# A change to a kernel

A Trainium2 kernel in raw Bass. Each change is traced through the code before it is run; then its result is given, and at the end why.

## The inputs

From the reference program:

~~~python
kernel_name = 'mk_seq_preln_d1_jaxref_r4_4ca510'
~~~

The reference program's inputs, by name, type and shape:

~~~text
L0_attn_hidden_states: float32 [2, 2048, 256]
L0_attn_w_qkv: float32 [768, 256]
L0_attn_b_qkv: float32 [768]
L0_ffn_ln1_w: float32 [256]
L0_ffn_ln1_b: float32 [256]
L0_ffn_ln2_w: float32 [256]
L0_ffn_ln2_b: float32 [256]
L0_ffn_conv_w: float32 [256, 1, 3]
L0_ffn_attn_w: float32 [256, 768]
L0_ffn_proj_w: float32 [256, 256]
L0_ffn_router_w: float32 [256, 4]
L0_ffn_expert_wv: float32 [4, 256, 2048]
L0_ffn_expert_proj: float32 [4, 1024, 256]
~~~

## The kernel

This version passes the check below. Parts that the changes do not touch are left out, as marked.

~~~python
import concourse.bass as bass
from concourse import mybir
from contextlib import ExitStack
FP32 = mybir.dt.float32
BF16 = mybir.dt.bfloat16
FP32R = mybir.dt.float32r
ALU = mybir.AluOpType
ACT = mybir.ActivationFunctionType
AX = mybir.AxisListType
B = 2
T = 2048
C = 256
P = 128
NT = T // P
CH = C // P
H = 16
D = C // H
HG = 4
NG = H // HG
QC = 512
NC = T // QC
TC = QC // P
VW = D + 1
NP = 12
HD = 32
ONES2 = 1.0019378662109375
E4 = 4
F = 4 * C
NE = B * NT + E4 - 1
# ... lines 30 to 33 left out
R_MAX = 3 * D
N = B * NT
class Phase:
    def __init__(self, nc, ctx, tag):
# ... lines 38 to 43 stand in the diff
    def __init__(self, nc, ctx):
        ph = Phase(nc, ctx, "N")
        self.st = ph.sb("st", [P, N, 6], FP32)
        self.mv = ph.sb("mv", [P, N, 2], FP32)
        self.ve = ph.sb("ve", [P, 2, N], FP32)
        self.sd = ph.sb("sd", [P, 2, N], FP32)
        self.rs = ph.sb("rs", [P, 2, N], FP32)
        self.nb = ph.sb("nb", [P, N], FP32)
        self.IDF = ph.sb("IDF", [P, P], FP32)
        self.summed = ph.sem("summed")
        self.var_ready = ph.sem("var_ready")
        self.sd_ready = ph.sem("sd_ready")
        self.loaded = ph.sem("loaded")
        self.x_stored = ph.sem("x_stored")
        self.stk_loaded = [ph.sem(f"stk_loaded{i}") for i in range(2)]
    def add_rows(self, dve, X, n):
        return dve.bn_stats(self.st[:, n, :], X[:, n, :])
    def sum_up(self, dve, b, last):
# ... lines 62 to 68 left out
        dve.tensor_scalar(self.ve[:, 0, t], self.mv[:, t, 1], EPS, None, ALU.add).then_inc(self.var_ready, 1)
        dve.tensor_scalar(self.ve[:, 1, t], self.mv[:, t, 1], 1.0 + EPS, EPS * EPS, ALU.mult, ALU.add).then_inc(self.var_ready, 1)
# ... lines 71 to 74 left out
    def invert(self, dve, b):
        t = slice(NT * b, NT * (b + 1))
        dve.wait_ge(self.sd_ready, b + 1)
        return dve.reciprocal(self.rs[:, :, t], self.sd[:, :, t])
class Projection:
    def __init__(self, nc, ctx):
        ph = Phase(nc, ctx, "PC")
        self.W = ph.ctx.enter_context(nc.sbuf_tensor("WPC", [P, CH, 3 * C], FP32, side="right"))
        self.RC = ph.ctx.enter_context(nc.sbuf_tensor("RCPC", [P, NT, 2, D], FP32, side="right"))
        self.RS = ph.ctx.enter_context(nc.sbuf_tensor("RSPC", [P, NT, 2, D], FP32, side="right"))
        self.LW = ph.ctx.enter_context(nc.sbuf_tensor("LWPC", [P, CH], FP32, side="right"))
        self.LB = ph.ctx.enter_context(nc.sbuf_tensor("LBPC", [P, CH], FP32, side="right"))
        self.CW = ph.ctx.enter_context(nc.sbuf_tensor("CWPC", [P, CH, 3], FP32, side="right"))
        self.N_CONST = 16 * 6
def local_phase(nc, PS, V, X, norm, later, src, w_dram, bias_c, bias_v, even_odd, identf, x_out):
    ctx = ExitStack()
    with ctx:
        ph = Phase(nc, ctx, "A")
        sb, sem = ph.sb, ph.sem
        G = N // TC
        R = 4
        NB = QC // HD
        W = sb("W", [P, CH, 3 * C], FP32)
        IDF = norm.IDF
        BC = sb("BC", [P, 2, CH], FP32)
        BV = sb("BV", [P, C], FP32)
        EO = sb("EO", [P, 2], FP32)
        BQ = sb("BQ", [P, CH], FP32)
        BK = sb("BK", [P, CH, 2], FP32)
        ZB = sb("ZB", [P, QC], BF16)
        st = sb("st", [P, N, 6], FP32)
        mv = sb("mv", [P, N, 2], FP32)
        ve = sb("ve", [P, N], FP32)
        sd = sb("sd", [P, N], FP32)
        rs = sb("rs", [P, N], FP32)
# ... lines 110 to 113 left out
        mx = sb("mx", [P, R * NB], FP32)
        sm = sb("sm", [P, R * NB, HD], FP32)
        pr = sb("pr", [P, 2, R, 2, 2 * CH, P // HD, HD], FP32)
        yT = sb("yT", [P, HG, D, P], FP32)
        rd = sb("rd", [P, 2, TC, HG], FP32)
        yo = sb("yo", [P, 4, HG, TC, D], FP32)
        pT = PS[:, 0, 0:C].rearrange("p (c t) -> p c t", c=CH)
        pQ = PS[:, 1, :]
        pV = PS[:, 2, 0:C]
        pO = PS[:, 3, :]
# ... lines 124 to 126 left out
        consts = sem("consts")
        rows = [sem(f"rows{k}") for k in range(G)]
        ones = sem("ones")
        dch = sem("dch")
# ... lines 131 to 133 left out
        hn_ready = sem("hn_ready")
# ... lines 135 to 140 left out
        s_done = sem("s_done")
# ... lines 142 to 144 left out
        pv_done = sem("pv_done")
        yt_ready = sem("yt_ready")
        y_done = sem("y_done")
        y_ready = sem("y_ready")
# ... lines 149 to 238 left out
            def link(ins):
                chain[0] += 1
                ins.then_inc(dch, 1)
                dve.wait_ge(dch, chain[0])
# ... lines 243 to 283 left out
            def results(u):
                dve.wait_ge(y_done, u + 1)
                o = pY[u % 2].rearrange("p (s j w) -> p s j w", s=TC, j=HG)
                link(dve.reciprocal(rd[:, u % 2, :, :], o[:, :, :, D]))
                if u >= 4:
                    dve.wait_ge(x_ready, u - 3)
                dve.tensor_tensor(yo[:, u % 4, :, :, :].rearrange("p j s d -> p s j d"), o[:, :, :, 0:D],
                                  rd[:, u % 2, :, :].unsqueeze(3).broadcast_to([P, TC, HG, D]), ALU.mult).then_inc(y_ready, 1)
# ... lines 292 to 328 left out
            def transposes(n):
                pe.wait_ge(hn_ready, n + 1)
                if n:
                    pe.wait_ge(ht_ready, n)
                if turned[0]:
                    pe.wait_ge(y_ready, turned[0])
                for c in range(CH):
                    last = pe.transpose(pT[:, c, :], hn[:, n % 4, c * P:(c + 1) * P], IDF[:, :])
                last.then_inc(tp_done, 1)
# ... lines 338 to 416 left out
def project_phase(nc, PS, V, X, norm, con, pt, stacks):
    ctx = ExitStack()
    with ctx:
        ph = Phase(nc, ctx, "PB")
        sb, sem = ph.sb, ph.sem
        W, RC, RS, LW, LB, CW = con.W, con.RC, con.RS, con.LW, con.LB, con.CW
        IDF, mv, rs = norm.IDF, norm.mv, norm.rs
# ... lines 424 to 430 left out
        pT = [PS[:, i, 0:CH * P].rearrange("p (c t) -> p c t", c=CH) for i in (0, 1)]
        pQ = [PS[:, i, :] for i in (2, 3)]
        pV = [PS[:, i, 0:C] for i in (4, 5)]
        pP = [PS[:, i, :].rearrange("p (n t) -> p n t", n=4) for i in (6, 7)]
        zeroed = sem("zeroed")
        dch = sem("dch")
        hn_ready = sem("hn_ready")
# ... lines 438 to 512 left out
            def link(ins):
                chain[0] += 1
                ins.then_inc(dch, 1)
                dve.wait_ge(dch, chain[0])
# ... lines 517 to 584 left out
        def _(pe):
            def transpose_rows(n):
                pe.wait_ge(hn_ready, n + 1)
# ... lines 588 to 592 left out
            def project(n):
                k, i = divmod(n, TC)
                pe.wait_ge(hc_ready, k + 1)
                if n >= 2:
                    pe.wait_ge(ro_ready, n - 1)
                    pe.wait_ge(v_ready, n - 1)
                def rows_of(c):
                    return hc[:, k % 2, c, i * P:(i + 1) * P]
                for c in range(CH):
                    pe.matmul(pQ[n % 2], rows_of(c), W[:, c, 0:2 * C], start=(c == 0), stop=(c == CH - 1))
                for c in range(CH):
                    last = pe.matmul(pV[n % 2], rows_of(c), W[:, c, 2 * C:3 * C], start=(c == 0), stop=(c == CH - 1))
                last.then_inc(qkv_done, 1)
# ... lines 606 to 612 left out
            pe.wait_ge(norm.loaded, con.N_CONST)
# ... lines 614 to 621 left out
def stack_loads(pt, stk, g, c):
    b, hg = divmod(g, NG)
    half, r0 = divmod(hg * HG * D, P)
    t = slice(c * QC, (c + 1) * QC)
    loads = []
    for n in range(len(PARTS_Q)):
        for a in range(2):
            part = (PARTS_Q, PARTS_K)[a][n]
            rows = pt[b, 4 * part + 2 * a + half, r0:r0 + HG * D, t].rearrange("(j x d) t -> x d j t", x=2, d=D)
            for x in range(2):
# ... lines 632 to 638 stand in the diff
        sb, sem = ph.sb, ph.sem
        GG = B * NG
        E = HG
        LEAD = 21
# ... lines 643 to 649 stand in the diff
            n = len(full) + TC
            return [diagonal.pop(0) if not full or i in places(n) else full.pop(0) for i in range(n)]
# ... lines 652 to 655 left out
        STEPS = [(c, kt, max(0, kt - TC * c) * P) for c in CHUNKS
                 for kt in spread(range(TC * c), range(TC * c, TC * (c + 1)), of_steps)]
        PAIRS = [(c, i, k, p) for c in CHUNKS
                 for i, k in spread([(i, k) for i in range(TC) for k in range(c)], [(i, c) for i in reversed(range(TC))], of_pairs)
                 for p in range(HG // 2)]
        NS = len(STEPS)
        assert len(PAIRS) == 2 * NS
        BEGIN = [min(s for s in range(NS) if STEPS[s][0] == c) for c in CHUNKS]
        LAST = [max(s for s in range(NS) if STEPS[s][0] == c) for c in CHUNKS]
        TAKEN = [max(n for n in range(2 * NS) if PAIRS[n][0] == c) // 2 - LEAD for c in CHUNKS]
        MROW = {t + 2: q for q, t in enumerate(TAKEN)}
        RESULT = {s + PVLAG + 2: q for q, s in enumerate(LAST)}
        def width(c, i, k):
            return min(QC, P * (TC * c + i + 1) - QC * k)
        def beside(s):
            items = []
            if 0 <= s + LEAD < NS * GG:
                g, r = divmod(s + LEAD, NS)
                items += [("scores", g, n) for n in (2 * r, 2 * r + 1)]
# ... lines 675 to 705 stand in the diff
        consts = sem("consts")
        masks = sem("masks")
# ... lines 708 to 714 stand in the diff
        nm_ready = sem("nm_ready")
        nmr_ready = sem("nmr_ready")
        m_loaded = sem("m_loaded")
# ... lines 718 to 726 stand in the diff
        @block.sync
        def _(sp):
            def background(s):
                g, r = divmod(s, NS)
                if r < STACKS and g + 1 < GG:
                    if r == 0 and g + 1 >= NPAR:
                        sp.wait_ge(s_done, E * NS * (g + 2 - NPAR))
                    sp.wait_ge(s_done, max(1, E * s))
                    loads = [load for c in range(NC) for load in stack_loads(pt, stk[(g + 1) % NPAR], g + 1, c)]
                    for dst, rows in loads[r * N_LOAD // STACKS:(r + 1) * N_LOAD // STACKS]:
                        sp.dma_start(dst, rows).then_inc(stk_loaded[(g + 1) % NPAR], 16)
                elif later:
# ... lines 739 to 744 stand in the diff
                sp.wait_ge(nmr_ready, n + 1)
                if g >= NPAR:
                    sp.wait_ge(s_done, E * NS * (g - NPAR + 1))
                if n:
                    sp.wait_ge(m_loaded, 64 * n)
                for e in range(HG):
# ... lines 751 to 788 stand in the diff
            act.wait_ge(masks, 3)
            for s in range(NS * GG + PVLAG + 2):
                for e in range(E):
                    if s < NS * GG:
                        off = STEPS[s % NS][2]
                        n = E * s + e
                        act.wait_ge(s_done, n + 1)
                        if n >= NP:
                            act.wait_ge(pv_done, (n - NP) // E + 1)
                        act.activation(PR[:, n % NP, off:QC], pS[n % 3][:, off:QC], ACT.Exp).then_inc(e_done, 1)
                    if e == 0:
                        g, r = divmod(s - PVLAG - 1, NS)
                        if r in LAST and g >= 0:
# ... lines 802 to 816 stand in the diff
                dve.wait_ge(m_put, n + 1)
# ... lines 818 to 848 stand in the diff
                dve.tensor_copy(HV[:, :, :].rearrange("p x t -> p (x t)"), OT[:, 0, 0:2 * P]).then_inc(masks, 1)
                dve.tensor_copy(MQ[:, :, :].rearrange("p x t -> p (x t)"), OT[:, 1, 0:2 * P]).then_inc(masks, 1)
                dve.tensor_copy(MK[:, :, :].rearrange("p x t -> p (x t)"), OT[:, 1, 2 * P:4 * P]).then_inc(masks, 1)
            for kind, g, m in order:
                n = place[kind, g, m]
                if (kind, g, m) == first_masked:
                    put_masks()
                if kind == "scores":
# ... lines 857 to 874 stand in the diff
                w = width(c, i, k)
                out = pM[n % 2]
# ... lines 877 to 880 left out
                if k == c:
# ... lines 882 to 884 left out
                        pe.matmul(out[:, x, w - P:w], HV[r, 0, :], MQ[r, 0, :], start=False, stop=False)
                    for x in range(2):
# ... lines 887 to 910 stand in the diff
                if heads[0] == 0 and r in BEGIN:
                    pe.wait_ge(m_loaded, 64 * (NC * g + CHUNKS.index(c) + 1))
                diagonal = kt >= TC * c
                for e in heads:
                    n = E * s + e
                    if n >= 3:
                        pe.wait_ge(e_done, n - 2)
                    rows = rows_of(e % 2, R_MAX + 1)
                    last = pe.matmul(pS[n % 3][:, off:QC], stk[g % NPAR][rows, 1, e // 2, kt * P:(kt + 1) * P],
                                     stk[g % NPAR][rows, 0, e // 2, c * QC + off:(c + 1) * QC], start=True, stop=not diagonal)
                    if not diagonal:
                        last.then_inc(s_done, 1)
                if diagonal:
                    for e in heads:
                        rows = rows_of(e % 2, P // 2)
                        pe.matmul(pS[(E * s + e) % 3][:, off:off + P // 2], HV[rows, 0, :], MK[rows, 0, 0:P // 2], start=False, stop=False)
                    for e in heads:
                        rows = rows_of(e % 2, P // 2)
                        pe.matmul(pS[(E * s + e) % 3][:, off:off + P], HV[rows, 1, :], MK[rows, 1, :], start=False, stop=True).then_inc(s_done, 1)
            def weigh(s, half):
                g, r = divmod(s, NS)
                b, hg = divmod(g, NG)
                c, kt, off = STEPS[r]
# ... lines 934 to 940 stand in the diff
                    cols = slice(off, QC)
                    if half:
                        return
                for j in range(HG):
                    last = pe.matmul(pO[HD * j:HD * j + VW, cols], V[:, NT * b + kt, HG * hg + j, :],
                                     PR[:, (E * s + j) % NP, cols], start=r in BEGIN, stop=r in LAST and half == 1)
                if half or r in BEGIN:
                    last.then_inc(pv_done, 1)
            for s in range(FIRST, END):
                if s == 0:
                    pe.wait_ge(ones_put, 16 * 2 * NPAR)
                    pe.wait_ge(zeroed, 1)
                    pe.matmul(pO, ZB[:, 0:P], ZB[:, :], start=True, stop=True)
                items = beside(s)
# ... lines 955 to 967 left out
                if late and not begins:
                    weigh(s - PVLAG, 1)
                for t in items[2:]:
# ... lines 971 to 977 stand in the diff
        sb, sem = ph.sb, ph.sem
# ... lines 979 to 1008 stand in the diff
        var_ready = sem("var_ready")
        sd_ready = sem("sd_ready")
        hn_ready = sem("hn_ready")
        res_ready = sem("res_ready")
# ... lines 1013 to 1015 left out
        l_ready = sem("l_ready")
        stored = sem("stored")
# ... lines 1018 to 1033 stand in the diff
                sp.wait_ge(res_ready, TC * (k + 1))
                sp.dma_start(rows_out[:, t, :], HR[:, t, :]).then_inc(stored, 16)
# ... lines 1036 to 1051 stand in the diff
                    act.wait_ge(var_ready, k + 1)
# ... lines 1053 to 1064 stand in the diff
                    act.wait_ge(h_done, m + 1)
                    if m >= NR:
                        act.wait_ge(l_done, m - NR + 1)
                    for c in range(CH):
                        last = act.activation(hT[:, m % NR, c, :], pH[m % 2][:, c, :], ACT.Identity,
                                              scale=mem.LNW[:, c:c + 1], bias=mem.LNB[:, c:c + 1])
                    last.then_inc(hT_ready, 1)
        @block.vector
        def _(dve):
            chain = [0]
            def link(ins):
                chain[0] += 1
# ... lines 1077 to 1089 stand in the diff
                    for n in range(s - TC, s):
                        last = dve.bn_aggr(mv[:, n, :], st[:, n, :])
                    link(last)
                    dve.tensor_scalar(ve[:, t], mv[:, t, 1], EPS, None, ALU.add).then_inc(var_ready, 1)
                m = s - TC - 1
                if m >= 0 and m % TC == 0:
                    t = slice(m, m + TC)
# ... lines 1097 to 1122 stand in the diff
                if m >= 2:
                    pe.wait_ge(hT_ready, m - 1)
                for c in range(CH):
                    last = pe.transpose(pH[m % 2][:, c, :], H2[:, m, c * P:(c + 1) * P], mem.IDF[:, :])
                last.then_inc(h_done, 1)
            def route(m):
                pe.wait_ge(hT_ready, m + 1)
# ... lines 1130 to 1141 stand in the diff
                    route(n - BACK - LAG)
def expert_phase(nc, PS, mem, wp, rows, out):
    ctx = ExitStack()
    with ctx:
        ph = Phase(nc, ctx, "D")
        sb, sem = ph.sb, ph.sem
        LG, WL = mem.LG, mem.WV
# ... lines 1149 to 1164 left out
        base = sb("base", [P, E4], FP32)
# ... lines 1166 to 1168 left out
        place = sb("place", [P, N], FP32)
# ... lines 1170 to 1174 left out
        dst = sb("dst", [P, NE], mybir.dt.uint32)
# ... lines 1176 to 1186 left out
        yo = sb("yo", [P, 2, C], FP32)
# ... lines 1188 to 1198 left out
        dch = sem("dch")
# ... lines 1200 to 1222 left out
        o_stored = mem.o_stored
# ... lines 1224 to 1279 left out
            def link(ins):
                chain[0] += 1
                ins.then_inc(dch, 1)
                dve.wait_ge(dch, chain[0])
# ... lines 1284 to 1344 left out
            def y_out(j):
                dve.wait_ge(d_done, j + 1)
                if j >= 2:
                    dve.wait_ge(o_stored[j % 2], 16 * (j // 2))
                dve.tensor_tensor(yo[:, j % 2, :], pD, xs[:, j % NX, C:2 * C], ALU.add).then_inc(yo_ready, 1)
# ... lines 1350 to 1364 left out
        def _(pe):
            pe.wait_ge(mem.loaded, 16 * mem.n_loads)
            pe.wait_ge(oh_ready, 1)
            pe.matmul(pA, mem.LOWER[:, :], oh2, start=True, stop=True)
            pe.matmul(pB, mem.ONE[:, :], oh2, start=True, stop=True).then_inc(cnt_done, 1)
# ... lines 1370 to 1374 left out
            def rows_in(j):
                pe.wait_ge(xs_loaded[j % NX], 16 * (j // NX + 1))
                if j:
                    pe.wait_ge(xt_ready, j)
                for c in range(CH):
                    last = pe.transpose(pX[:, c, :], xs[:, j % NX, c * P:(c + 1) * P], mem.IDF[:, :])
                last.then_inc(x_tr, 1)
# ... lines 1382 to 1408 left out
            def down(j, e):
                pe.wait_ge(ut_ready, j + 1)
                if j == 0:
                    pe.wait_ge(wp_loaded, 16 * E4)
# ... lines 1413 to 1421 left out
            for j in range(NE):
                e = pe.value_load(eid[0:1, j:j + 1], min_val=0, max_val=E4 - 1)
                up(j, e)
                if j + 1 < NE:
                    rows_in(j + 1)
                if j:
                    down(j - 1, before)
                hidden(j)
# ... lines 1430 to 1475 stand in the diff
            later = [(con.W[:, :, :], wB), (con.RC[:, :, :, :], ropec), (con.RS[:, :, :, :], ropes),
                     (con.LW[:, :], ln1w), (con.LB[:, :], ln1b), (con.CW[:, :, :], cw)]
# ... lines 1478 to 1492 stand in the diff
    import concourse.bacc as bacc
    from concourse.bass_utils import run_bass_kernel_spmd as run
    def lay(name):
        return np.ascontiguousarray(inputs[name])
    def halves(w):
# ... lines 1498 to 1528 left out
    arrays.update({
# ... lines 1530 to 1536 left out
        "tiles": np.arange(NE, dtype=np.float32)[None],
        "one": np.ones((P, P), np.float32),
        "iota": np.ascontiguousarray(np.broadcast_to(np.arange(P, dtype=np.float32)[None], (P, P))),
        "row": np.arange(P, dtype=np.float32)[:, None].copy(),
    })
# ... lines 1542 to 1549 stand in the diff
    res = run(nc, [{k + "_dram": a for k, a in arrays.items()}], core_ids=[0])
    return res.results[0]["out_dram"].reshape(B, T, C)
~~~

## The check

Each version is built for the chip and then run in the instruction-level simulator with its race detector on. The run must end, and the outputs must be finite and agree with the reference within bounds. A version can fail by a data race, a semaphore race, a deadlock, NaN or inf, wrong values, a read of memory that it has not written, or a refusal by the build. The simulator fills memory that was never written with NaN and refuses most reads of bytes that still belong to an earlier tile.

## Change 1, to the kernel above

~~~diff
--- before.py
+++ after.py
@@ -38,6 +38,8 @@
         self.nc, self.ctx, self.tag = nc, ctx, tag
     def sb(self, name, shape, dt):
         return self.ctx.enter_context(self.nc.sbuf_tensor(name + self.tag, shape, dt))
+    def right(self, name, shape, dt):
+        return self.ctx.enter_context(self.nc.sbuf_tensor(name + self.tag, shape, dt, side="right"))
     def sem(self, name):
         return self.ctx.enter_context(self.nc.semaphore(name + self.tag))
 class Norm:
@@ -632,7 +634,50 @@
                 r = R_BASE[x] + n * D
                 loads.append((stk[:, :, :, :].bitcast(FP32)[r:r + D, a, :, t], rows[x]))
     return loads
-def attend_causal(nc, PS, V, norm, stk0, pt, mask_q, mask_k, identb, halves, y_out, early):
+class Results:
+    def __init__(self, nc, ctx, V, dram):
+        ph = Phase(nc, ctx, "Y")
+        self.N = B * NG * NC
+        self.CHUNKS = [2, 0, 3, 1]
+        self.dram = dram
+        self.OT = ph.right("OT", [P, 2, QC], FP32)
+        self.DEN = ph.right("DEN", [P, 2, QC], FP32)
+        self.YT = [V[:, NT * b:NT * (b + 1), :, :].rearrange("p n h w -> p (n h w)")[:, 0:CH * T].rearrange("p (c t) -> p c t", c=CH)
+                   for b in range(B)]
+        self.ready = ph.sem("ready")
+        self.den_free = ph.sem("den_free")
+        self.den_put = ph.sem("den_put")
+        self.inverted = ph.sem("inverted")
+        self.stored = [ph.sem(f"stored{i}") for i in range(2)]
+        self.loaded = [[ph.sem(f"loaded{b}{c}") for c in range(NC)] for b in range(B)]
+    def spread(self, sp, n):
+        sp.wait_ge(self.ready, n + 1)
+        sp.wait_ge(self.den_free, n)
+        for j in range(HG):
+            sp.dma_start(self.DEN[HD * j:HD * j + D, n % 2, :],
+                         self.OT[HD * j + D:HD * j + VW, n % 2, :].unsqueeze(1).broadcast_to([1, D, QC])).then_inc(self.den_put, 16)
+    def invert(self, dve, n):
+        dve.wait_ge(self.den_put, 64 * (n + 1))
+        dve.reciprocal(self.DEN[:, n % 2, :], self.DEN[:, n % 2, :]).then_inc(self.inverted, 1)
+    def scale(self, pool, n):
+        pool.wait_ge(self.inverted, n + 1)
+        pool.tensor_tensor(self.OT[:, n % 2, :], self.OT[:, n % 2, :], self.DEN[:, n % 2, :], ALU.mult).then_inc(self.den_free, 1)
+    def store(self, sp, n):
+        g, q = divmod(n, NC)
+        b, hg = divmod(g, NG)
+        c = self.CHUNKS[q]
+        half, r0 = divmod(hg * HG * D, P)
+        sp.wait_ge(self.den_free, n + 2)
+        for j in range(HG):
+            sp.dma_start(self.dram[b, half, r0 + D * j:r0 + D * (j + 1), c * QC:(c + 1) * QC],
+                         self.OT[HD * j:HD * j + D, n % 2, :]).then_inc(self.stored[n % 2], 16)
+    def wait_stored(self, sp, n):
+        for i in range(2):
+            sp.wait_ge(self.stored[i], 64 * ((n - i + 1) // 2))
+    def load(self, sp, b, f, c):
+        t = slice(c * QC, (c + 1) * QC)
+        sp.dma_start(self.YT[b][:, f, t], self.dram[b, f, :, t]).then_inc(self.loaded[b][c], 16)
+def attend_causal(nc, PS, V, norm, mem, res, stk0, pt, mask_q, mask_k, identb, halves, early):
     ctx = ExitStack()
     with ctx:
         ph = Phase(nc, ctx, "TB")
@@ -643,7 +688,7 @@
         PVLAG = 2
         STACKS = 16
         NPAR = 2
-        NY = 4
+        PAST = 7
         CHUNKS = [2, 0, 3, 1]
         def spread(full, diagonal, places):
             full, diagonal = list(full), list(diagonal)
@@ -675,31 +720,36 @@
             for base in range(s // NS * NS - NS, s // NS * NS + 3 * NS, NS):
                 if 0 <= base < NS * GG and s - base in MROW:
                     items.append(("maxima", base // NS, MROW[s - base]))
-                if 0 <= base < NS * GG and s - base in RESULT:
-                    items.append(("results", base // NS, RESULT[s - base]))
             return items
+        def results_of(s):
+            return [(base // NS, RESULT[s - base]) for base in range(s // NS * NS - NS, s // NS * NS + NS, NS)
+                    if 0 <= base < NS * GG and s - base in RESULT]
         def masked(kind, g, m):
             return kind == "scores" and PAIRS[m][0] == PAIRS[m][2]
-        FIRST, END = -LEAD, NS * GG + PVLAG + 4
+        FIRST, END = -LEAD, NS * GG + PVLAG + 2
         order = [item for s in range(FIRST, END) for item in beside(s)]
         place = {item: n for n, item in enumerate(order)}
+        n_taken = [sum(kind == "scores" for kind, _, _ in order[:n]) for n in range(len(order) + 1)]
+        inverses = {}
+        for s in range(NS * GG):
+            for g, q in results_of(s):
+                near = [item for d in range(2, PAST - 1) for item in beside(s + d) if item[0] == "scores"]
+                if near:
+                    inverses[min(near, key=lambda item: width(*PAIRS[item[2]][:3]))] = NC * g + q
+        n_turned = [n - n_taken[n] for n in range(len(order) + 1)]
         stk = [stk0, sb("stk1", [P, 2, HG // 2, T], FP32R)]
         stk32 = [t[:, :, :, :].bitcast(FP32) for t in stk]
         PR = sb("PR", [P, NP, QC], FP32)
-        OT = sb("OT", [P, 2, QC], FP32)
-        YO = sb("YO", [P, NY, TC, HG * D], FP32)
-        IDF = norm.IDF
+        OT, DEN = res.OT, res.DEN
         IDB = sb("IDB", [P, P], BF16)
         HV = sb("HV", [P, 2, P], FP32R)
         MQ = sb("MQ", [P, 2, P], FP32R)
         MK = sb("MK", [P, 2, P], FP32R)
         ZB = sb("ZB", [P, QC], BF16)
-        ON = sb("ON", [1, QC], FP32)
+        ON = PR[0:1, 0, :]
         mx = sb("mx", [P, 2, HG, TC, NC], FP32)
-        mm = sb("mm", [P, HG, TC], FP32)
         nmb = sb("nmb", [P, 2, HG * TC], BF16)
         nmr = sb("nmr", [HG * TC, 2, P], FP32)
-        rden = sb("rden", [P, TC, HG], FP32)
         pM = [PS[:, 2 * i:2 * i + 2, :] for i in range(2)]
         pS = [PS[:, i, :] for i in (4, 5, 6)]
         pO = PS[:, 7, :]
@@ -708,7 +758,6 @@
         zeroed = sem("zeroed")
         on_ready = sem("on_ready")
         ones_put = sem("ones_put")
-        dch = sem("dch")
         stk_loaded = norm.stk_loaded
         m_put = sem("m_put")
         m_got = sem("m_got")
@@ -718,9 +767,6 @@
         s_done = sem("s_done")
         e_done = sem("e_done")
         pv_done = sem("pv_done")
-        ot_ready = sem("ot_ready")
-        y_ready = sem("y_ready")
-        y_stored = [sem(f"y_stored{i}") for i in range(NY)]
         early_done = sem("early_done")
         N_LOAD = 2 * 2 * len(PARTS_Q) * NC
         block = ctx.enter_context(nc.Block())
@@ -739,6 +785,12 @@
                     sp.wait_ge(s_done, E * s)
                     dst, rows = later.pop(0)
                     sp.dma_start(dst, rows).then_inc(early_done, 16)
+                elif constants:
+                    sp.wait_ge(s_done, E * s)
+                    dst, rows = constants.pop(0)
+                    sp.dma_start(dst, rows).then_inc(mem.loaded, 16)
+                elif g > NG and halves_ahead:
+                    values_ahead(s)
             def maxima(g, q):
                 n = NC * g + q
                 c = CHUNKS[q]
@@ -751,38 +803,44 @@
                     r = R_BASE[e % 2] + R_MAX
                     sp.dma_start(stk32[g % NPAR][r:r + 1, 0, e // 2, c * QC:(c + 1) * QC],
                                  nmr[TC * e:TC * (e + 1), n % 2, :]).then_inc(m_loaded, 16)
-            def results(g, q):
-                n = NC * g + q
-                sp.wait_ge(y_ready, n + 1)
-                sp.dma_start(y_out(g // NG, g % NG, CHUNKS[q]), YO[:, n % NY, :, :]).then_inc(y_stored[n % NY], 16)
+            def values_ahead(s):
+                sp.wait_ge(pv_done, NS * NG)
+                res.wait_stored(sp, NC * NG)
+                sp.wait_ge(s_done, E * s)
+                res.load(sp, 0, *halves_ahead.pop(0))
             sp.dma_start(IDB[:, :], identb).then_inc(consts, 16)
             sp.dma_start(OT[:, 0, 0:2 * P].rearrange("p (x t) -> p x t", x=2), halves).then_inc(consts, 16)
             sp.dma_start(OT[:, 1, 0:2 * P].rearrange("p (x t) -> p x t", x=2), mask_q).then_inc(consts, 16)
             sp.dma_start(OT[:, 1, 2 * P:4 * P].rearrange("p (x t) -> p x t", x=2), mask_k).then_inc(consts, 16)
             later = list(early)
             n_early = len(later)
+            constants = list(mem.loads)
+            halves_ahead = [(f, c) for c in range(NC) for f in range(CH)]
             for s in range(FIRST, END):
                 for kind, g, q in beside(s):
                     if kind == "maxima":
                         maxima(g, q)
-                    if kind == "results":
-                        results(g, q)
+                for g, q in results_of(s):
+                    res.spread(sp, NC * g + q)
+                for g, q in results_of(s - PAST):
+                    res.store(sp, NC * g + q)
                 if 0 <= s < NS * GG:
                     background(s)
             sp.wait_ge(early_done, 16 * n_early)
-            for i in range(NY):
-                sp.wait_ge(y_stored[i], 16 * (NC * GG // NY))
         @block.gpsimd
         def _(pool):
             pool.memset(ZB[:, :], 0.0).then_inc(zeroed, 1)
-            pool.memset(ON[:, :], 1.0).then_inc(on_ready, 1)
+            pool.memset(ON, 1.0).then_inc(on_ready, 1)
+            pool.memset(DEN[:, :, :], 1.0).then_inc(res.den_free, 1)
             pool.wait_ge(on_ready, 1)
             for g in range(NPAR):
                 for x in range(2):
                     r = R_BASE[x] + R_MAX
                     pool.dma_start(stk32[g][r:r + 1, 1, :, :].rearrange("o p (n q) -> o (p n) q", q=QC),
-                                   ON[:, :].unsqueeze(1).broadcast_to([1, HG // 2 * NC, QC])).then_inc(ones_put, 16)
+                                   ON.unsqueeze(1).broadcast_to([1, HG // 2 * NC, QC])).then_inc(ones_put, 16)
             pool.wait_ge(ones_put, 16 * 2 * NPAR)
+            for n in range(res.N - 1):
+                res.scale(pool, n)
         @block.scalar
         def _(act):
             act.wait_ge(zeroed, 1)
@@ -802,15 +860,10 @@
                             n = NC * g + LAST.index(r)
                             act.wait_ge(pv_done, NS * g + r + 1)
                             if n >= 2:
-                                act.wait_ge(m_got, place["results", (n - 2) // NC, (n - 2) % NC] + 1)
-                            act.activation(OT[:, n % 2, :], pO, ACT.Copy).then_inc(ot_ready, 1)
+                                act.wait_ge(res.stored[n % 2], 64 * (n // 2))
+                            act.activation(OT[:, n % 2, :], pO, ACT.Copy).then_inc(res.ready, 1)
         @block.vector
         def _(dve):
-            chain = [0]
-            def link(ins):
-                chain[0] += 1
-                ins.then_inc(dch, 1)
-                dve.wait_ge(dch, chain[0])
             def take_scores(g, m, n):
                 c, i, k, p = PAIRS[m]
                 q = NC * g + CHUNKS.index(c)
@@ -818,31 +871,17 @@
                 dve.reduce_max(mx[:, q % 2, 2 * p:2 * p + 2, i, k], pM[n % 2][:, :, 0:width(c, i, k)], AX.X).then_inc(m_got, 1)
             def maxima(g, c, n):
                 q = NC * g + CHUNKS.index(c)
-                dve.wait_ge(m_got, n)
-                link(dve.reduce_max(mm[:, :, :], mx[:, q % 2, :, :, 0:c + 1], AX.X))
-                dve.tensor_scalar(nmb[:, q % 2, :], mm[:, :, :].rearrange("p j i -> p (j i)"), -1.0, None, ALU.mult)\
-                   .then_inc(nm_ready, 1)
-                dve.wait_ge(nm_ready, q + 1)
+                dve.wait_ge(m_got, n_taken[n])
+                if q >= 2:
+                    dve.wait_ge(nmr_ready, q - 1)
+                dve.reduce_max(nmb[:, q % 2, :], mx[:, q % 2, :, :, 0:c + 1].rearrange("p j i k -> p (j i) k"), AX.X).then_inc(nm_ready, 1)
             def take_maxima(g, q, n):
                 q = NC * g + q
                 dve.wait_ge(m_put, n + 1)
                 if q >= 2:
                     dve.wait_ge(m_loaded, 64 * (q - 1))
-                dve.tensor_copy(nmr[:, q % 2, :], pM[n % 2][:, 0, :].bitcast(BF16)[0:HG * TC, 0:P]).then_inc(nmr_ready, 1)
-                dve.wait_ge(nmr_ready, q + 1)
-                dve.sem_inc(m_got, 1)
-            def take_results(g, q, n):
-                q = NC * g + q
-                dve.wait_ge(m_put, n + 1)
-                x = pM[n % 2][:, 0, :].rearrange("p (i j w) -> p i j w", i=TC, j=HG)
-                link(dve.reciprocal(rden[:, :, :], x[:, :, :, D]))
-                if q >= NY:
-                    dve.wait_ge(y_stored[q % NY], 16 * (q // NY))
-                yo = YO[:, q % NY, :, :]
-                dve.tensor_tensor(yo.rearrange("p i (j d) -> p i j d", j=HG), x[:, :, :, 0:D],
-                                  rden[:, :, :].unsqueeze(3).broadcast_to([P, TC, HG, D]), ALU.mult).then_inc(y_ready, 1)
-                dve.wait_ge(y_ready, q + 1)
-                dve.sem_inc(m_got, 1)
+                dve.tensor_scalar(nmr[:, q % 2, :], pM[n % 2][:, 0, :].bitcast(BF16)[0:HG * TC, 0:P], -1.0, None, ALU.mult)\
+                   .then_inc(nmr_ready, 1)
             first_masked = next(item for item in order if masked(*item))
             def put_masks():
                 dve.wait_ge(consts, 64)
@@ -857,18 +896,24 @@
                     take_scores(g, m, n)
                     if m + 1 == 2 * NS or PAIRS[m + 1][0] != PAIRS[m][0]:
                         maxima(g, PAIRS[m][0], n + 1)
-                elif kind == "maxima":
+                else:
                     take_maxima(g, m, n)
-                else:
-                    take_results(g, m, n)
+                if (kind, g, m) in inverses:
+                    res.invert(dve, inverses[kind, g, m])
+            for n in range(len(inverses), res.N - 1):
+                res.invert(dve, n)
         @block.tensor
         def _(pe):
             def rows_of(x, n):
                 return slice(R_BASE[x], R_BASE[x] + n)
+            def banks_free(n):
+                if n >= 2 and order[n - 2][0] == "scores":
+                    pe.wait_ge(m_got, n_taken[n - 1])
+                elif n >= 2:
+                    pe.wait_ge(nmr_ready, n_turned[n - 1])
             def score_max(g, m, n):
                 c, i, k, p = PAIRS[m]
-                if n >= 2:
-                    pe.wait_ge(m_got, n - 1)
+                banks_free(n)
                 if m == 0:
                     pe.wait_ge(stk_loaded[g % NPAR], 16 * N_LOAD * (g // NPAR + 1))
                 qt = TC * c + i
@@ -887,24 +932,18 @@
                         r = rows_of(x, P // 2)
                         last = pe.matmul(out[:, x, w - P // 2:w], HV[r, 1, :], MQ[r, 1, P // 2:P], start=False, stop=True)
                 last.then_inc(m_put, 1)
-            def transposes(kind, g, q, n):
+            def turn_maxima(g, q, n):
                 q = NC * g + q
-                pe.wait_ge(m_got, n - 1)
-                if kind == "maxima":
-                    pe.wait_ge(nm_ready, q + 1)
-                    pe.wait_ge(consts, 64)
-                    last = pe.transpose(pM[n % 2][:, 0, :].bitcast(BF16)[0:HG * TC, 0:P], nmb[:, q % 2, :], IDB[:, :])
-                else:
-                    pe.wait_ge(ot_ready, q + 1)
-                    for i in range(TC):
-                        last = pe.transpose(pM[n % 2][:, 0, i * P:(i + 1) * P], OT[:, q % 2, i * P:(i + 1) * P], IDF[:, :])
-                last.then_inc(m_put, 1)
+                banks_free(n)
+                pe.wait_ge(nm_ready, q + 1)
+                pe.wait_ge(consts, 64)
+                pe.transpose(pM[n % 2][:, 0, :].bitcast(BF16)[0:HG * TC, 0:P], nmb[:, q % 2, :], IDB[:, :]).then_inc(m_put, 1)
             def item(kind, g, m):
                 n = place[kind, g, m]
                 if kind == "scores":
                     score_max(g, m, n)
                 else:
-                    transposes(kind, g, m, n)
+                    turn_maxima(g, m, n)
             def score(s, heads):
                 g, r = divmod(s, NS)
                 c, kt, off = STEPS[r]
@@ -934,7 +973,7 @@
                 if half == 0:
                     pe.wait_ge(e_done, E * (s + 1))
                     if r in BEGIN:
-                        pe.wait_ge(ot_ready, NC * g + CHUNKS.index(c))
+                        pe.wait_ge(res.ready, NC * g + CHUNKS.index(c))
                 w = (QC - off) // 2
                 cols = slice(off + half * w, off + (half + 1) * w)
                 if r in BEGIN:
@@ -971,7 +1010,7 @@
                     item(*t)
                 if begins:
                     weigh(s - PVLAG, 0)
-def router_phase(nc, PS, mem, norm, yB, x1d, projw, rw, ln2w, ln2b, rows_out):
+def router_phase(nc, PS, mem, norm, res, x1d, rows_out):
     ctx = ExitStack()
     with ctx:
         ph = Phase(nc, ctx, "C")
@@ -979,30 +1018,25 @@
         LG = mem.LG
         NR = 4
         LAG, BACK = 2, 9
-        PW = sb("PW", [P, CH, C], FP32)
-        RW = sb("RW", [P, CH, E4], FP32)
-        YY = sb("YY", [P, N, C], FP32)
+        NV = 16
+        PW, RW = mem.PW, mem.RW
+        YY = sb("YY", [P, NV, C], FP32)
         HR = sb("HR", [P, N, 2 * C], FP32)
         H2 = HR[:, :, 0:C]
         RES = HR[:, :, C:2 * C]
-        yT = sb("yT", [P, NR, CH, P], FP32)
         hT = sb("hT", [P, NR, CH, P], FP32)
         st = sb("st", [P, N, 6], FP32)
         mv = sb("mv", [P, N, 2], FP32)
         ve = sb("ve", [P, N], FP32)
         sd = sb("sd", [P, N], FP32)
         rs = sb("rs", [P, N], FP32)
-        pT = [PS[:, i, 0:C].rearrange("p (c t) -> p c t", c=CH) for i in (0, 1)]
-        pH = [PS[:, i, 0:C].rearrange("p (c t) -> p c t", c=CH) for i in (2, 3)]
-        pP = [PS[:, i, 0:C] for i in (4, 5)]
+        NP_ = 4
+        pP = [PS[:, i, 0:C] for i in range(NP_)]
+        pH = [PS[:, i, 0:C].rearrange("p (c t) -> p c t", c=CH) for i in (4, 5)]
         pL = PS[:, 6, 0:N * E4]
         NL = N // TC
-        consts = sem("consts")
-        y_loaded = [sem(f"y_loaded{i}") for i in range(NL)]
         x1_loaded = [sem(f"x1_loaded{i}") for i in range(NL)]
         y0_ready = sem("y0_ready")
-        t_done = sem("t_done")
-        T_ready = sem("T_ready")
         p_done = sem("p_done")
         dch = sem("dch")
         y1_ready = sem("y1_ready")
@@ -1018,16 +1052,23 @@
         block = ctx.enter_context(nc.Block())
         @block.sync
         def _(sp):
-            sp.dma_start(PW[:, :, :], projw).then_inc(consts, 16)
-            for k in range(NL + 1):
-                if k < NL:
-                    t = slice(TC * k, TC * (k + 1))
-                    sp.dma_start(YY[:, t, :], yB[:, t, :]).then_inc(y_loaded[k], 16)
-                if k:
-                    t = slice(TC * (k - 1), TC * k)
-                    sp.dma_start(RES[:, t, :], x1d[:, t, :]).then_inc(x1_loaded[k - 1], 16)
-            for dst, s in mem.loads:
-                sp.dma_start(dst, s).then_inc(mem.loaded, 16)
+            def rows_in(k):
+                t = slice(TC * k, TC * (k + 1))
+                sp.dma_start(RES[:, t, :], x1d[:, t, :]).then_inc(x1_loaded[k], 16)
+            rows_in(0)
+            rows_in(1)
+            res.wait_stored(sp, res.N - 1)
+            for f in range(CH):
+                res.load(sp, 1, f, 0)
+            res.store(sp, res.N - 1)
+            rows_in(2)
+            rows_in(3)
+            res.wait_stored(sp, res.N)
+            for c in range(1, NC):
+                for f in range(CH):
+                    res.load(sp, 1, f, c)
+                rows_in(NC + c - 1)
+            rows_in(NL - 1)
             for k in range(NL):
                 t = slice(TC * k, TC * (k + 1))
                 sp.wait_ge(hn_ready, TC * (k + 1))
@@ -1036,16 +1077,14 @@
             sp.wait_ge(stored, 16 * NL)
         @block.gpsimd
         def _(pool):
+            res.scale(pool, res.N - 1)
             for n in range(N):
                 pool.wait_ge(x1_loaded[n // TC], 16)
                 pool.wait_ge(y1_ready, n + 1)
-                pool.tensor_tensor(RES[:, n, :], RES[:, n, :], YY[:, n, :], ALU.add).then_inc(res_ready, 1)
+                pool.tensor_tensor(RES[:, n, :], RES[:, n, :], YY[:, n % NV, :], ALU.add).then_inc(res_ready, 1)
         @block.scalar
         def _(act):
-            act.dma_start(RW[:, :, :], rw).then_inc(consts, 16)
-            act.dma_start(mem.LNW[:, :], ln2w).then_inc(consts, 16)
-            act.dma_start(mem.LNB[:, :], ln2b).then_inc(consts, 16)
-            act.wait_ge(consts, 64)
+            act.wait_ge(mem.loaded, 16 * mem.n_loads)
             for n in range(N + BACK):
                 k, i = divmod(n - BACK + 2, TC)
                 if i == 0 and 0 <= k < NL:
@@ -1053,12 +1092,11 @@
                     t = slice(TC * k, TC * (k + 1))
                     act.activation(sd[:, t], ve[:, t], ACT.Sqrt).then_inc(sd_ready, 1)
                 if n < N:
-                    act.wait_ge(t_done, n + 1)
-                    if n >= NR:
-                        act.wait_ge(p_done, n - NR + 1)
-                    act.activation(yT[:, n % NR, :, :], pT[n % 2], ACT.Copy).then_inc(T_ready, 1)
                     act.wait_ge(x1_loaded[n // TC], 16)
-                    act.activation(YY[:, n, :], RES[:, n, :], ACT.Identity, scale=norm.rs[:, 0, n:n + 1],
+                    if n >= NV:
+                        act.wait_ge(hn_ready, n - NV + 1)
+                        act.wait_ge(res_ready, n - NV + 1)
+                    act.activation(YY[:, n % NV, :], RES[:, n, :], ACT.Identity, scale=norm.rs[:, 0, n:n + 1],
                                    bias=norm.nb[:, n:n + 1]).then_inc(y0_ready, 1)
                 m = n - BACK
                 if m >= 0:
@@ -1077,13 +1115,15 @@
                 ins.then_inc(dch, 1)
                 dve.wait_ge(dch, chain[0])
             for s in range(N + TC + 1):
+                if s == 3:
+                    res.invert(dve, res.N - 1)
                 if s < N:
                     dve.wait_ge(p_done, s + 1)
                     dve.wait_ge(y0_ready, s + 1)
-                    dve.tensor_tensor(YY[:, s, :], pP[s % 2], YY[:, s, :], ALU.add).then_inc(y1_ready, 1)
+                    dve.tensor_tensor(YY[:, s % NV, :], pP[s % NP_], YY[:, s % NV, :], ALU.add).then_inc(y1_ready, 1)
                 if 0 <= s - 1 < N:
                     dve.wait_ge(y1_ready, s)
-                    last = dve.bn_stats(st[:, s - 1, :], YY[:, s - 1, :])
+                    last = dve.bn_stats(st[:, s - 1, :], YY[:, (s - 1) % NV, :])
                 if 0 < s <= N and s % TC == 0:
                     t = slice(s - TC, s)
                     link(last)
@@ -1097,26 +1137,20 @@
                     dve.wait_ge(sd_ready, m // TC + 1)
                     link(dve.reciprocal(rs[:, t], sd[:, t]))
                 if 0 <= m < N:
-                    dve.tensor_scalar(H2[:, m, :], YY[:, m, :], mv[:, m, 0:1], rs[:, m:m + 1], ALU.subtract, ALU.mult)\
+                    dve.tensor_scalar(H2[:, m, :], YY[:, m % NV, :], mv[:, m, 0:1], rs[:, m:m + 1], ALU.subtract, ALU.mult)\
                        .then_inc(hn_ready, 1)
             dve.wait_ge(l_done, N)
             dve.tensor_copy(LG[:, :, :].rearrange("p n e -> p (n e)"), pL).then_inc(l_ready, 1)
             dve.wait_ge(l_ready, 1)
         @block.tensor
         def _(pe):
-            def transposes(n):
-                pe.wait_ge(y_loaded[n // TC], 16)
-                if n >= 2:
-                    pe.wait_ge(T_ready, n - 1)
+            def project(n):
+                b, i = divmod(n, NT)
+                pe.wait_ge(res.loaded[b][i // TC], 16 * CH)
+                if n >= NP_:
+                    pe.wait_ge(y1_ready, n - NP_ + 1)
                 for c in range(CH):
-                    last = pe.transpose(pT[n % 2][:, c, :], YY[:, n, c * P:(c + 1) * P], mem.IDF[:, :])
-                last.then_inc(t_done, 1)
-            def project(n):
-                pe.wait_ge(T_ready, n + 1)
-                if n >= 2:
-                    pe.wait_ge(y1_ready, n - 1)
-                for c in range(CH):
-                    last = pe.matmul(pP[n % 2], yT[:, n % NR, c, :], PW[:, c, :], start=(c == 0), stop=(c == CH - 1))
+                    last = pe.matmul(pP[n % NP_], res.YT[b][:, c, i * P:(i + 1) * P], PW[:, c, :], start=(c == 0), stop=(c == CH - 1))
                 last.then_inc(p_done, 1)
             def transposes_back(m):
                 pe.wait_ge(hn_ready, m + 1)
@@ -1130,12 +1164,10 @@
                 for c in range(CH):
                     last = pe.matmul(pL[:, E4 * m:E4 * (m + 1)], hT[:, m % NR, c, :], RW[:, c, :], start=(c == 0), stop=(c == CH - 1))
                 last.then_inc(l_done, 1)
-            pe.wait_ge(consts, 64)
+            pe.wait_ge(mem.loaded, 16 * mem.n_loads)
             for n in range(N + BACK + LAG):
                 if n < N:
-                    transposes(n)
-                if 0 <= n - LAG < N:
-                    project(n - LAG)
+                    project(n)
                 if 0 <= n - BACK < N:
                     transposes_back(n - BACK)
                 if n - BACK - LAG >= 0:
@@ -1430,46 +1462,41 @@
                 before = e
             down(NE - 1, before)
 class Memory:
-    pass
-def expert_layer(nc, PS, WV, norm, yB, x1d, projw, rw, ln2w, ln2b, wp, rank, reset, lower, tiles, one, iota, row, rows, out, o_stored):
-    ctx = ExitStack()
-    with ctx:
+    def __init__(self, nc, ctx, norm, o_stored, projw, rw, ln2w, ln2b, rank, reset, lower, tiles, one, iota, row):
         ph = Phase(nc, ctx, "M")
-        mem = Memory()
-        mem.LNW = ph.sb("LNW", [P, CH], FP32)
-        mem.LNB = ph.sb("LNB", [P, CH], FP32)
-        mem.LG = ph.sb("LG", [P, N, E4], FP32)
-        mem.WV = WV
-        mem.o_stored = o_stored
-        mem.IDF = norm.IDF
-        mem.RANK = ph.sb("RANK", [P, E4], FP32)
-        mem.RESET = ph.sb("RESET", [P, E4 * N], FP32)
-        mem.LOWER = ph.sb("LOWER", [P, P], FP32)
-        mem.ONE = ph.sb("ONE", [P, P], FP32)
-        mem.IOTA = ph.sb("IOTA", [P, P], FP32)
-        mem.ROW = ph.sb("ROW", [P, 1], FP32)
-        mem.TILE = ph.sb("TILE", [1, NE], FP32)
-        mem.loaded = ph.sem("loaded")
-        loads = [(mem.RANK[:, :], rank), (mem.RESET[:, :], reset), (mem.LOWER[:, :], lower),
-                 (mem.ONE[:, :], one), (mem.TILE[:, :], tiles), (mem.IOTA[:, :], iota), (mem.ROW[:, :], row)]
-        mem.n_loads = len(loads)
-        mem.loads = loads
-        def across(t):
-            return t.rearrange("(n p) c -> p n c", p=P)
-        router_phase(nc, PS, mem, norm, across(yB), across(x1d), projw, rw, ln2w, ln2b, across(rows))
-        expert_phase(nc, PS, mem, wp, rows, out)
+        self.LNW = ph.right("LNW", [P, CH], FP32)
+        self.LNB = ph.right("LNB", [P, CH], FP32)
+        self.PW = ph.right("PW", [P, CH, C], FP32)
+        self.RW = ph.right("RW", [P, CH, E4], FP32)
+        self.LG = ph.right("LG", [P, N, E4], FP32)
+        self.IDF = norm.IDF
+        self.RANK = ph.right("RANK", [P, E4], FP32)
+        self.RESET = ph.right("RESET", [P, E4 * N], FP32)
+        self.LOWER = ph.right("LOWER", [P, P], FP32)
+        self.ONE = ph.right("ONE", [P, P], FP32)
+        self.IOTA = ph.right("IOTA", [P, P], FP32)
+        self.ROW = ph.right("ROW", [P, 1], FP32)
+        self.TILE = ph.right("TILE", [1, NE], FP32)
+        self.o_stored = o_stored
+        self.loaded = ph.sem("loaded")
+        self.loads = [(self.PW[:, :, :], projw), (self.RW[:, :, :], rw), (self.LNW[:, :], ln2w), (self.LNB[:, :], ln2b),
+                      (self.RANK[:, :], rank), (self.RESET[:, :], reset), (self.LOWER[:, :], lower),
+                      (self.ONE[:, :], one), (self.TILE[:, :], tiles), (self.IOTA[:, :], iota), (self.ROW[:, :], row)]
+        self.n_loads = len(self.loads)
 def build(nc, x, wA, bAc, bAv, eo, ln1w, ln1b, cw, wB, ropec, ropes, mqk, mkq, identf, identb, halves, projw, rw, ln2w, ln2b, wv, wp,
-          rank, reset, lower, tiles, one, iota, row, ptB, x1d, yB, hr, out):
+          rank, reset, lower, tiles, one, iota, row, ptB, x1d, yT, hr, out):
     with ExitStack() as ctx:
         PS = ctx.enter_context(nc.psum_tensor("PS", [P, 8, QC], FP32))
         o_stored = [ctx.enter_context(nc.semaphore(f"o_stored{i}")) for i in range(2)]
         def batch(t):
             r = t.rearrange("(b i p) c -> b p i c", b=B, p=P)
             return lambda b: r[b]
-        y_rows = yB.rearrange("(b c i s) (g w) -> b g c s i w", b=B, c=NC, i=TC, g=NG)
+        def across(t):
+            return t.rearrange("(n p) c -> p n c", p=P)
         norm = Norm(nc, ctx)
+        values = ctx.enter_context(ExitStack())
+        V = values.enter_context(nc.sbuf_tensor("V", [P, N, H, VW], FP32))
         inner = ctx.enter_context(ExitStack())
-        V = inner.enter_context(nc.sbuf_tensor("V", [P, N, H, VW], FP32))
         with ExitStack() as front:
             X = front.enter_context(nc.sbuf_tensor("X", [P, N, C], FP32, side="right"))
             con = Projection(nc, front)
@@ -1478,15 +1505,19 @@
             local_phase(nc, PS, V, X, norm, later, batch(x), wA, bAc, bAv, eo, identf, batch(x1d))
             stk0 = inner.enter_context(nc.sbuf_tensor("stk0", [P, 2, HG // 2, T], FP32R))
             project_phase(nc, PS, V, X, norm, con, ptB, lambda c: stack_loads(ptB, stk0, 0, c))
+        mem = Memory(nc, ctx, norm, o_stored, projw, rw, ln2w, ln2b, rank, reset, lower, tiles, one, iota, row)
         WV = ctx.enter_context(nc.sbuf_tensor("WV", [P, E4 * CH * 2 * F], FP32R, side="right"))
         step = CH * 2 * F
         WV32 = WV[:, :].bitcast(FP32)
         early = [(WV32[:, e * step + c * 2 * F + k * QC:e * step + c * 2 * F + (k + 1) * QC], wv[e][:, c, k * QC:(k + 1) * QC])
                  for e in range(E4) for c in range(CH) for k in range(2 * F // QC)]
-        attend_causal(nc, PS, V, norm, stk0, ptB, mqk, mkq, identb, halves, lambda b, g, c: y_rows[b, g, c],
-                      early)
+        mem.WV = WV
+        res = Results(nc, values, V, yT)
+        attend_causal(nc, PS, V, norm, mem, res, stk0, ptB, mqk, mkq, identb, halves, early)
         inner.close()
-        expert_layer(nc, PS, WV, norm, yB, x1d, projw, rw, ln2w, ln2b, wp, rank, reset, lower, tiles, one, iota, row, hr, out, o_stored)
+        router_phase(nc, PS, mem, norm, res, across(x1d), across(hr))
+        values.close()
+        expert_phase(nc, PS, mem, wp, hr, out)
 def kernel(**inputs):
     import ml_dtypes
     import numpy as np
@@ -1542,8 +1573,8 @@
     nc = bacc.Bacc("TRN2", target_bir_lowering=False, num_devices=1)
     args = [nc.dram_tensor(k + "_dram", a.shape, mybir.dt.from_np(a.dtype), kind="ExternalInput").ap() for k, a in arrays.items()]
     args.append(nc.dram_tensor("ptB_dram", (B, 8, P, T), FP32, kind="Internal").ap())
-    for k, rows in (("x1d", B * T), ("yB", B * T), ("hr", B * T)):
-        args.append(nc.dram_tensor(k + "_dram", (rows, 2 * C if k == "hr" else C), FP32, kind="Internal").ap())
+    for k, shape in (("x1d", (B * T, C)), ("yT", (B, CH, P, T)), ("hr", (B * T, 2 * C))):
+        args.append(nc.dram_tensor(k + "_dram", shape, FP32, kind="Internal").ap())
     o = nc.dram_tensor("out_dram", (B * T, C), FP32, kind="ExternalOutput").ap()
     args.append(o)
     build(nc, *args)
~~~

### Trace

1. Hunks in order.
   - `right` allocator.
   - New `Results`: OT, DEN, YT views of V, semaphores ready, den_free, den_put, inverted, stored, loaded.
   - Attention: PAST=7, `results_of`, `inverses`, END lowered to NS*GG+4, ON aliased onto PR slot 0, YO/mm/rden/dch dropped.
   - SP: constants and V-half loads in the background, spread and store replacing results.
   - Pool: DEN memset and scales. ACT: OT reuse on `stored`.
   - DVE: max straight to bf16 nmb, negation moved to nmr. PE: `banks_free`, no result transposes.
   - Router: projection directly from YT, YY ring of 16, pP on banks 0-3, pH on 4-5, last result finished there.
   - Memory on the right side; yT DRAM tensor; `values` stack.

2. Space in attention, bytes per partition. Norm 2432, V 34816, two stacks 65536, PR 24576, OT+DEN 8192, IDB 256, HV/MQ/MK 3072, ZB 1024, mx 512, nmb 64, nmr 1024, WV 65536. That makes 207040. Memory adds 8+8+2048+32+512+16+512+512+512+512+4+140=4816, giving 211856; rounding the small tensors up adds about 112. The Trainium skill's SBUF page gives about 208 KiB usable, 212992. It fits.

3. ON inside PR[0:1,0,:]. ACT writes PR slot 0 only after s_done 1. PE does `pe.wait_ge(ones_put, 16 * 2 * NPAR)` at s=0, before any score, so all reads of ON have landed. Closed by that line.

4. Step counts. NS=4+8+12+16=40, chunk order 2,0,3,1, LAST = 11,15,31,39, RESULT = 15,19,35,43. Last spread: base 280+43=323, and END=324 includes it. Stores reach s-7 ≤ 316, so n=30 (s=322) is the last in attention; n=31 is stored in the router, as are its invert and scale. The counts agree.

5. DVE maxima. m_got now counts scores only. `banks_free(n)` waits for n_taken[n-1] or n_turned[n-1], each counting item n-2. Maxima reduce waits n_taken[n], which covers all its scores. nmb slot reuse waits nmr_ready ≥ q-1, meaning transpose q-2 was consumed. The (j i) merge has strides 16 and 4, so it is a legal view. -max of a bf16 value equals the old rounding. A max into bf16 is not a sum. No fault in values seen.

6. OT reuse. ACT for n waits stored[n%2] ≥ 64*(n//2): n=2 gives 64, n=3 gives 64, n=31 gives 960. Store n-2 is issued at s+7, while result n comes at least 16 steps after n-2, so no cycle. Scale(n) runs after inverted, which follows den_put, so it does not write OT under the spread's read, provided den_put really means spread n.

7. V overwritten by YT[0]: 4096 of 4352 words per batch. `values_ahead` runs for g>4 and waits pv_done ≥ 160, all batch-0 weighing, and wait_stored(16) gives 512 on both parities. YT[1] loads come in the router block. Closed. The 32 early loads and 11 constants are gone within the first two groups' free steps; 8 halves fit in g=5.

8. Router ring. ACT writes YY[n%16] after hn_ready and res_ready ≥ n-15, which cover row n-16's last readers. pP reuse waits y1_ready ≥ n-3, row n-4's reader. Each loaded[b][c] gets exactly 32 before use. Sound.

9. DEN memset. It increments den_free to 1, but `spread(0)` waits den_free ≥ 0, which waits for nothing. Pool then waits only on_ready, raised by the earlier memset. The link to spread(0) is only Pool's issue order: its DMAs come later and raise ones_put. On Pool the Trainium skill (GPSIMD page) says that consecutive instructions are no barrier. A weak ordering, noted.

10. den_put: can increments of spread(n+1) meet invert(n)'s wait? DVE waits `64 * (n + 1)`. SP's spread(n+1) waits ready ≥ n+2 and den_free ≥ n+1, the latter being scale(n-1). Neither includes spread(n) landing or invert(n). What else lies between on SP? Take n=0 at s=15 and n=1 at s=19. MROW = -8,-4,12,20, so SP has no maxima wait in steps 16 to 19. `store(0)` waits den_free but stands at s=22. Background(15..18) waits only s_done ≤ 72.

11. Does DVE's blocked invert hold PE back instead? Invert(0) follows a score item in beside(17..20), r=38..41. Widths there include chunk 1's last pairs at r=38,39; the selection picks the narrowest. If it is the first item of step 18, its m_got is incremented before the invert, so PE takes the next two items and stalls only at the second item of step 19. PE thus finishes score(18); ACT's step 18 waits s_done ≥ 73 and pv_done 16, then raises ready to 2. SP may issue spread(1), den_free ≥ 1 being met by the memset. Even an item in step 17 leaves step 18's first head possible, though the exact interleaving is in omitted lines.

12. So DVE's wait for 64 can coexist with eight DMAs raising den_put. The DMA page of the Trainium skill says two DMAs in flight sharing one semaphore can satisfy the earlier threshold early, and completion is not FIFO. By contrast the m_loaded stream has `sp.wait_ge(m_loaded, 64 * n)` before reissue; spread has no such wait. For later pairs the gap is 8 or more, with stores or further items between; the 15 to 19 gap recurs in every group, for instance 295 and 299.

13. Weighing. Space, steps, OT and V reuse close. The memset order is a possible data race, weaker because Pool issue order and ones_put stand between. The den_put wait meeting increments of the next spread is unordered by every printed wait, so a semaphore race is the forecast. It is less than certain, since the omitted PE interleaving and `of_pairs` could tighten it.

Verdict before the run: it fails with a semaphore race (chance of passing: 35 in 100).

### Result

The version failed with a data race.

~~~text
RaceCondition: Single-core race (core 0)
WRITE(DENY) without proper synchronization with prior op WRITE(DENY) which is Pool instruction #76, but this WRITE is only synchronized with Pool instructions through #75. The current op is SDMA packets on HWDGE queue of SP (qSPDynamicHW) engines 0,1,2,3,4,5,6,7,8,9,10,11,12,13,14,15 (#139 on engine 0).
Prior Instruction I-5847 :  PL Memset out=[dt.float32@DENY_set:[[1024, 128], [1, 1024]]] mode=Const constant=1065353216  update:S[den_freeY]++1
Current Instruction I-4779 :  SP DMACopy wait:S[den_freeY]>=0 out=[dt.float32@DENY_set:[[1024, 16], [1, 1], [1, 512]]] in=[dt.float32@OTY_set+16384:[[1024, 1], [0, 16], [1, 512]]] queue=qSPDynamicHW mode=Copy oob_is_err=True cce_op=AluOpType.bypass single_packet=False ant_dge_precooked=False  update:S[den_putY]+=16
~~~

## Trying a fix

Step 9 found it: instruction #76 on Pool is the DEN memset raising `den_freeY`, and the SP copy of `spread(0)` waits for at least 0. The wait needs a floor of 1. Steps 10 to 12 leave `den_put` unordered between spreads; a wait for `64 * n` mends that too.

~~~diff
--- before.py
+++ after.py
@@ -653,5 +653,6 @@
     def spread(self, sp, n):
         sp.wait_ge(self.ready, n + 1)
-        sp.wait_ge(self.den_free, n)
+        sp.wait_ge(self.den_free, max(n, 1))
+        sp.wait_ge(self.den_put, 64 * n)
         for j in range(HG):
             sp.dma_start(self.DEN[HD * j:HD * j + D, n % 2, :],
~~~

`spread(0)` now follows the memset directly; for n of 1 and more the count is unchanged, as `scale(n - 2)` raises `den_free` to n. The `den_put` wait orders new increments after the counted ones. It needs only DMAs already issued, so it adds no cycle. The main risk is another race or a deadlock among omitted PE lines that the early stop hid. Chance of passing: 77 in 100.

The patched version passed the check.

The pass confirms that the floor of 1 orders `spread(0)` after the memset, which cures the fault, though the patched version was not run on a chip. No run tested the `den_put` wait alone, so its need is not proven. It makes SP wait for the previous spread to land before issuing the next. The forecast's "as `scale(n - 2)` raises `den_free` to n" is false for n=1: there the memset alone supplies the 1.

## Why change 1 failed

The deciding rule is that a wait orders only what its count requires, so a threshold of 0 orders nothing. It follows from the code's own `sp.wait_ge(self.den_free, n)`. Nothing protected these lines before the change, since `DEN` did not exist. The chain through `ones_put` does not help: Pool issues those DMAs after `pool.wait_ge(on_ready, 1)`, which proves the memset of `ON` complete, not that of `DEN`.

For a chip this is unclear. The Trainium skill's GPSIMD page says completion does not hold back the next Pool instruction and that cores advance separately. But `spread(0)` follows many score steps, so an actual late memset write looks unlikely; not run. If one landed late, it could replace denominators, or their reciprocals, with 1.0.

The trace in hindsight. Step 9 had the pair and the wait of 0, then let it go as "A weak ordering, noted". Step 13 ranked it lower because "Pool issue order and ones_put stand between", taking that for partial protection, although the page cited in step 9 denies that issue order means completion. The wait of 0 is fixed in the code, and `spread(0)` precedes `spread(1)`, so this fault is met before the suspected `den_put` race on any schedule.

The hazard of steps 10 to 12 is left open by the printed waits. Whether `ready` can reach 2 before `invert(0)` has passed depends on PE lines that are left out, as step 11 says. No run tested it: the failing run stopped earlier, and the patched version closes it. There `spread(n + 1)` waits for `den_put` ≥ 64 * (n + 1), the same count as `invert(n)`, so its increments are ordered after those that `invert(n)` counts and are safe even if that wait has not yet passed. The space and step counts recount correctly.

To carry over. When an initialising write increments a counter that later users wait on, work out the wait value for the first user: a threshold of 0 orders nothing. To the race detector, the completion of a later DMA on Pool proves, of the earlier Pool compute, only what Pool had waited for or drained, not the memset issued just before it.
